# A change to a kernel

A Trainium2 kernel in Tile for eight cores. Each change is traced through the code before it is run; then its result is given, and at the end why.

## The inputs

From the reference program:

~~~python
kernel_name = 'mk_conv_seq_d2_conv_nchw512_r4_c5bf84'
~~~

The reference program's inputs, by name, type and shape, before any split over the cores:

~~~text
x: bfloat16 [8, 128, 32, 32]
L0_conv_ln1_g: bfloat16 [128]
L0_conv_ln1_b: bfloat16 [128]
L0_conv_in_w: bfloat16 [384, 128]
L0_conv_in_b: bfloat16 [384]
L0_conv_out_w: bfloat16 [128, 128]
L0_conv_out_b: bfloat16 [128]
L0_conv_ln2_g: bfloat16 [128]
L0_conv_ln2_b: bfloat16 [128]
L0_conv_fc1_w: bfloat16 [256, 128]
L0_conv_fc1_b: bfloat16 [256]
L0_conv_fc2_w: bfloat16 [128, 256]
L0_conv_fc2_b: bfloat16 [128]
L1_conv_wq: bfloat16 [64, 128]
L1_conv_bq: bfloat16 [64]
L1_conv_wk: bfloat16 [64, 128]
L1_conv_bk: bfloat16 [64]
L1_conv_wv: bfloat16 [64, 128]
L1_conv_bv: bfloat16 [64]
L1_conv_wo: bfloat16 [128, 64]
L1_conv_bo: bfloat16 [128]
~~~

## The kernel

This version passes the check below. Lines that stand in the diff are not repeated here, as marked.

~~~python
import ml_dtypes
import numpy as np
import concourse.bass as bass
from concourse import mybir
from concourse.libnrt import PhysicalAddress, get_dma_mask_from_physical, logical_to_physical_core_id
BF = mybir.dt.bfloat16
F32 = mybir.dt.float32
# ... lines 8 to 40 stand in the diff
        w_f1 = sb([128, 2, 128], BF, "w_f1")
        w_f2 = sb([128, 256], BF, "w_f2")
# ... lines 43 to 289 stand in the diff
                    base = arm.logical - r
                    dst = logical_to_physical_core_id(base + (r ^ 1), arm.node_id_4)
                    m = get_dma_mask_from_physical(arm.pa.phys, dst)
                    pa_ = PhysicalAddress.from_phys(dst, node_id=arm.node_id_4)
# ... lines 294 to 307 stand in the diff
                    base = arm.logical - r
                    dst = logical_to_physical_core_id(base, arm.node_id_4)
                    tot = 0
                    for q in range(1, 8):
                        src = logical_to_physical_core_id(base + q, arm.node_id_4)
                        m = get_dma_mask_from_physical(src, dst)
                        tot += bin(m).count("1")
                        if q == r:
                            pa_ = PhysicalAddress.from_phys(dst, node_id=arm.node_id_4)
# ... lines 317 to 339 stand in the diff
~~~

## The check

Each version is built for the chip and then run in the instruction-level simulator with its race detector on. The run must end, and the outputs must be finite and agree with the reference within bounds. A version can fail by a data race, a semaphore race, a deadlock, NaN or inf, wrong values, a read of memory that it has not written, or a refusal by the build. The simulator fills memory that was never written with NaN and refuses most reads of bytes that still belong to an earlier tile. Tile gives a tile its slot at its first write; tiles of one tag take their slots in the order in which the code first writes them, while other ready work may be reordered; a deadlock over slots is found when the kernel is built.

## Change 1, to the kernel above

~~~diff
--- before.py
+++ after.py
@@ -8,33 +8,51 @@
 ALU = mybir.AluOpType
 ACT = mybir.ActivationFunctionType
 ARMS = 256
-T = 512
+Q = 256
 def input_shard_spec():
     return {"x": (("core_a", "core_b"), None, "hbm", None)}
 def _constants():
-    c = np.zeros((128, 386), np.float32)
+    c = np.zeros((128, 388), np.float32)
     c[:, 0:128] = np.eye(128)
     c[:, 128:256] = np.eye(128) - 1.0 / 128
+    c[:, 256:384] = 1.0 / 128
     odd = (np.arange(128) // 16) % 2
-    c[:, 256] = 1 - odd
-    c[:, 257] = odd
-    c[:, 258] = 1.0 / 128
+    c[:, 384] = 1 - odd
+    c[:, 385] = odd
     return c.astype(ml_dtypes.bfloat16)
+class Chains:
+    def __init__(self):
+        self.free = {}
+        self.live = []
+    def add(self, gen, start):
+        self.live.append([start, len(self.live), gen])
+    def run(self):
+        while self.live:
+            self.live.sort(key=lambda c: (c[0], c[1]))
+            c = self.live[0]
+            try:
+                step = next(c[2])
+            except StopIteration:
+                self.live.pop(0)
+                continue
+            ready = c[0]
+            for eng, dur in step:
+                begin = max(c[0], self.free.get(eng, 0))
+                self.free[eng] = begin + dur
+                ready = max(ready, begin + dur)
+            c[0] = ready + 0.15
 def kernel(tc, ins, outs):
     nc = tc.nc
     out = outs[0]
     pe, act, dve, pool, sp = nc.tensor, nc.scalar, nc.vector, nc.gpsimd, nc.sync
-    with tc.sbuf_pool(name="w", bufs=1) as wp, tc.sbuf_pool(name="work", bufs=2) as wk, \
-            tc.psum_pool(name="ps", bufs=8) as psp:
+    with tc.sbuf_pool(name="w", bufs=1) as wp, tc.sbuf_pool(name="work", bufs=4) as wk, \
+            tc.psum_pool(name="ps", bufs=1) as psp:
         def sb(shape, dt, name, p=wp):
             return p.tile(shape, dt, name=name)
-        def bank(dt=F32, name="bk", cols=None):
-            return psp.tile([128, cols or (512 if dt == F32 else 1024)], dt, name=name, tag="b")
-        recv_a = sb([128, 2, 130], BF, "recv_a")
-        recv_o = sb([128, 2, 8, T], BF, "recv_o")
-        dve.memset(recv_o[:].rearrange("p a r t -> p (a r t)").bitcast(F32), 0.0)
-        x = sb([128, 2, T], BF, "x")
-        cst = sb([128, 386], BF, "cst")
+        def bank(dt=F32, name="bk"):
+            return psp.tile([128, 512 if dt == F32 else 1024], dt, name=name, tag="b", bufs=4)
+        x = sb([128, 2, 512], BF, "x")
+        cst = sb([128, 388], BF, "cst")
         w_in = sb([128, 3, 128], BF, "w_in")
         vecs = sb([128, 16], BF, "vecs")
         w_out = sb([128, 128], BF, "w_out")
@@ -43,247 +61,275 @@
         w_l = sb([64, 3, 128], BF, "w_l")
         w_lo = sb([128, 64], BF, "w_lo")
         v_l = sb([64, 4], BF, "v_l")
+        recv_a = sb([64, 2, 128], BF, "recv_a")
+        recv_o = sb([128, 2, 8, 512], BF, "recv_o")
         table = nc.inline_tensor(_constants(), name="own_consts")
-        sp.dma_start(out=x[:, 0, :], in_=ins["x"][0].rearrange("c h w -> c (h w)"))
-        act.dma_start(out=w_in[:], in_=ins["L0_conv_in_w"][:, :].rearrange("(k o) c -> o k c", k=3))
-        sp.dma_start(out=cst[:], in_=table[:, :])
         names = ["L0_conv_ln1_g", "L0_conv_ln1_b", "L0_conv_out_b", "L0_conv_ln2_g", "L0_conv_ln2_b", "L0_conv_fc2_b", "L1_conv_bo"]
         col = {n: i for i, n in enumerate(names)}
         def vec_dma(eng, n):
             i = col[n]
             eng.dma_start(out=vecs[:, i:i + 1], in_=ins[n][:].rearrange("(p o) -> p o", o=1))
-        vec_dma(act, "L0_conv_ln1_g")
+        act.dma_start(out=cst[:], in_=table[:, :])
+        sp.dma_start(out=x[:, 0, :], in_=ins["x"][0].rearrange("c h w -> c (h w)"))
+        act.dma_start(out=w_in[:], in_=ins["L0_conv_in_w"][:, :].rearrange("(k o) c -> o k c", k=3))
+        vec_dma(sp, "L0_conv_ln1_g")
+        sp.dma_start(out=vecs[:, 8:11], in_=ins["L0_conv_in_b"][:].rearrange("(k p) -> p k", p=128))
+        vec_dma(sp, "L0_conv_ln1_b")
         sp.dma_start(out=x[:, 1, :], in_=ins["x"][1].rearrange("c h w -> c (h w)"))
-        vec_dma(act, "L0_conv_ln1_b")
-        act.dma_start(out=vecs[:, 8:11], in_=ins["L0_conv_in_b"][:].rearrange("(k p) -> p k", p=128))
         sp.dma_start(out=w_out[:], in_=ins["L0_conv_out_w"][:, :])
+        sp.dma_start(out=w_f1[:], in_=ins["L0_conv_fc1_w"][:, :].rearrange("(k o) c -> o k c", k=2))
+        sp.dma_start(out=w_f2[:], in_=ins["L0_conv_fc2_w"][:, :])
+        vec_dma(sp, "L0_conv_ln2_g")
         vec_dma(sp, "L0_conv_out_b")
-        sp.dma_start(out=w_f1[:], in_=ins["L0_conv_fc1_w"][:, :].rearrange("(k o) c -> o k c", k=2))
-        vec_dma(sp, "L0_conv_ln2_g")
-        sp.dma_start(out=w_f2[:], in_=ins["L0_conv_fc2_w"][:, :])
         vec_dma(sp, "L0_conv_ln2_b")
         sp.dma_start(out=vecs[:, 11:13], in_=ins["L0_conv_fc1_b"][:].rearrange("(k p) -> p k", p=128))
         vec_dma(sp, "L0_conv_fc2_b")
-        for i, n in enumerate(["wq", "wk", "wv"]):
+        for i, n in enumerate(["wk", "wv", "wq"]):
             sp.dma_start(out=w_l[:, i, :], in_=ins["L1_conv_" + n][:, :])
         sp.dma_start(out=w_lo[:], in_=ins["L1_conv_wo"][:, :])
-        for i, n in enumerate(["bq", "bk", "bv"]):
+        for i, n in enumerate(["bk", "bv", "bq"]):
             sp.dma_start(out=v_l[:, i:i + 1], in_=ins["L1_conv_" + n][:].rearrange("(p o) -> p o", o=1))
         vec_dma(sp, "L1_conv_bo")
         ident = cst[:, 0:128]
         cmat = cst[:, 128:256]
-        inv_c = cst[:, 258:259]
+        avg = cst[:, 256:384]
+        flat = recv_o[:].rearrange("p a r t -> p (a r t)").bitcast(F32)
+        dve.memset(flat[:, 0:2200], 0.0)
+        pool.memset(flat[:, 2200:4096], 0.0)
         half_neg = sb([128, 4], F32, "half_neg")
         pool.memset(half_neg[:], -0.5)
-        v_sb = [sb([128, 8, 4, 18], BF, f"v_sb{j}") for j in range(2)]
-        for j in range(2):
-            pool.memset(v_sb[j][:], 1.0)
-        cc_ctx = tc.collective(replica_groups=[list(range(8))], shared_outs=[recv_a[:], recv_o[:]], sems=4)
-        with cc_ctx as cc:
-            mask = sb([128, 2], F32, "mask")
-            dve.tensor_copy(mask[:], cst[:, 256:258])
-            vf = sb([128, 16], F32, "vf")
-            dve.tensor_copy(vf[:, 0:1], vecs[:, 0:1])
-            gc1 = sb([128, 128], BF, "gc1")
-            dve.tensor_scalar(gc1[:], cmat, vf[:, 0:1], None, op0=ALU.mult)
+        v_sb = [sb([128, 4, 4, 18], BF, f"v_sb{u}") for u in range(4)]
+        for u in range(4):
+            pool.memset(v_sb[u][:, :, :, 16:18], 1.0)
+        warm = sb([128, 2], F32, "warm")
+        act.activation(warm[:, 0:1], half_neg[:, 0:1], ACT.Exp)
+        W = {}
+        def early_prep():
+            mask = W["mask"] = sb([128, 2], F32, "mask")
+            dve.tensor_copy(mask[:], cst[:, 384:386])
             pt = bank(BF, "pt")
             for k in range(3):
                 pe.transpose(pt[:, k * 128:(k + 1) * 128], w_in[:, k, :], ident)
+            yield ("PE", .4),
             in_t = sb([128, 384], BF, "in_t")
-            dve.tensor_copy(in_t[:], pt[:, 0:384])
+            act.activation(in_t[:, 0:256], pt[:, 0:256], ACT.Copy)
+            dve.tensor_copy(in_t[:, 256:384], pt[:, 256:384])
+            g1 = sb([128, 2], F32, "g1")
+            dve.tensor_copy(g1[:, 0:1], vecs[:, 0:1])
+            gc1 = sb([128, 128], BF, "gc1")
+            dve.tensor_scalar(gc1[:], cmat, g1[:, 0:1], None, op0=ALU.mult)
+            yield ("ACT", .27), ("DVE", .45)
             pw = bank(F32, "pw")
             pe.matmul(pw[:, 0:384], lhsT=gc1[:], rhs=in_t[:], start=True, stop=True)
-            wqk = sb([128, 256], BF, "wqk")
+            yield ("PE", .35),
+            wqk = W["wqk"] = sb([128, 256], BF, "wqk")
             act.activation(wqk[:], pw[:, 0:256], ACT.Copy)
-            wv = sb([128, 2, 4, 16], BF, "wv")
-            dve.tensor_copy(wv[:].rearrange("p h q d -> p q h d"), pw[:, 256:384].rearrange("p (q h d) -> p q h d", q=4, h=2))
+            wv = W["wv"] = sb([128, 2, 4, 16], BF, "wv")
+            act.activation(wv[:].rearrange("p h q d -> p q h d"), pw[:, 256:384].rearrange("p (q h d) -> p q h d", q=4, h=2), ACT.Copy)
+            yield ("ACT", .45),
             pb = bank(F32, "pb")
             pe.matmul(pb[:, 0:1], lhsT=in_t[:, 0:128], rhs=vecs[:, 1:2], start=True, stop=True)
             pe.matmul(pb[:, 1:2], lhsT=in_t[:, 256:384], rhs=vecs[:, 1:2], start=True, stop=True)
+            yield ("PE", .2),
             bq = sb([128, 1], F32, "bq")
             dve.tensor_tensor(bq[:], pb[:, 0:1], vecs[:, 8:9], op=ALU.add)
-            bqm = sb([128, 2], F32, "bqm")
+            bqm = W["bqm"] = sb([128, 2], F32, "bqm")
             dve.tensor_scalar(bqm[:], mask[:], bq[:], None, op0=ALU.mult)
-            bv = sb([128, 1], BF, "bv")
+            bv = W["bv"] = sb([128, 1], BF, "bv")
             dve.tensor_tensor(bv[:], pb[:, 1:2], vecs[:, 10:11], op=ALU.add)
-            def late_prep():
-                r = {}
-                pt2 = bank(BF, "pt2")
-                pe.transpose(pt2[:, 0:128], w_out[:], ident)
-                for k in range(2):
-                    pe.transpose(pt2[:, 128 + k * 128:256 + k * 128], w_f1[:, k, :], ident)
-                    pe.transpose(pt2[:, 384 + k * 128:512 + k * 128], w_f2[:, k * 128:(k + 1) * 128], ident)
-                pe.transpose(pt2[0:64, 640:768], w_lo[:], ident)
-                wot = sb([128, 128], BF, "wot")
-                act.activation(wot[:], pt2[:, 0:128], ACT.Copy)
-                f1t = sb([128, 256], BF, "f1t")
-                dve.tensor_copy(f1t[:], pt2[:, 128:384])
-                f2t = sb([128, 2, 128], BF, "f2t")
-                act.activation(f2t[:].rearrange("p k c -> p (k c)"), pt2[:, 384:640], ACT.Copy, scale=0.5)
-                lot = sb([64, 128], BF, "lot")
-                dve.tensor_copy(lot[:], pt2[0:64, 640:768])
-                dve.tensor_copy(vf[:, 3:4], vecs[:, 3:4])
-                gc2 = sb([128, 128], BF, "gc2")
-                dve.tensor_scalar(gc2[:], cmat, vf[:, 3:4], None, op0=ALU.mult)
-                p1 = bank(F32, "p1")
-                pe.matmul(p1[:, 0:1], lhsT=wot[:], rhs=bv[:], start=True, stop=True)
-                for k in range(2):
-                    pe.matmul(p1[:, 1 + k:2 + k], lhsT=f1t[:, k * 128:(k + 1) * 128], rhs=vecs[:, 4:5], start=True, stop=True)
-                bo = sb([128, 1], F32, "bo")
-                dve.tensor_tensor(bo[:], p1[:, 0:1], vecs[:, 2:3], op=ALU.add)
-                b1 = sb([128, 2], F32, "b1")
-                dve.tensor_tensor(b1[:], p1[:, 1:3], vecs[:, 11:13], op=ALU.add)
-                b1h = sb([128, 2], F32, "b1h")
-                dve.tensor_scalar(b1h[:], b1[:], 0.5, None, op0=ALU.mult)
-                b1b = sb([128, 2], BF, "b1b")
-                dve.tensor_copy(b1b[:], b1[:])
-                p2 = bank(F32, "p2")
-                for k in range(2):
-                    pe.matmul(p2[:, 0:128], lhsT=w_f1[:, k, :], rhs=f2t[:, k, :], start=k == 0, stop=k == 1)
-                r21 = sb([128, 128], BF, "r21")
-                act.activation(r21[:], p2[:, 0:128], ACT.Copy)
-                p3 = bank(F32, "p3")
-                pe.matmul(p3[:, 0:256], lhsT=gc2[:], rhs=f1t[:], start=True, stop=True)
-                pe.matmul(p3[:, 256:384], lhsT=gc2[:], rhs=r21[:], start=True, stop=True)
-                w1 = sb([128, 384], BF, "w1")
-                dve.tensor_copy(w1[:], p3[:, 0:384])
-                p4 = bank(F32, "p4")
-                for k in range(2):
-                    pe.matmul(p4[:, 0:1], lhsT=f2t[:, k, :], rhs=b1b[:, k:k + 1], start=k == 0, stop=k == 1)
-                b2 = sb([128, 1], F32, "b2")
-                dve.tensor_tensor(b2[:], p4[:, 0:1], vecs[:, 5:6], op=ALU.add)
-                p5 = bank(F32, "p5")
-                pe.matmul(p5[:, 0:128], lhsT=w_l[:, 1, :], rhs=w_l[:, 0, :], start=True, stop=True)
-                pe.matmul(p5[:, 128:256], lhsT=w_l[:, 2, :], rhs=lot[:], start=True, stop=True)
-                pe.matmul(p5[:, 256:257], lhsT=w_l[:, 1, :], rhs=v_l[:, 0:1], start=True, stop=True)
-                wkv = sb([128, 257], BF, "wkv")
-                act.activation(wkv[:, 0:128], p5[:, 0:128], ACT.Copy, scale=1.0 / 1024)
-                dve.tensor_copy(wkv[:, 128:256], p5[:, 128:256])
-                act.activation(wkv[:, 256:257], p5[:, 256:257], ACT.Copy, scale=1.0 / 1024)
-                p6 = bank(F32, "p6")
-                bk_b = v_l[:, 1:2].to_broadcast([64, 128])
-                bv_b = v_l[:, 2:3].to_broadcast([64, 128])
-                pe.matmul(p6[:, 0:128], lhsT=bk_b, rhs=w_l[:, 0, :], start=True, stop=True)
-                pe.matmul(p6[:, 128:256], lhsT=bv_b, rhs=lot[:], start=True, stop=True)
-                pe.matmul(p6[:, 256:257], lhsT=bk_b, rhs=v_l[:, 0:1], start=True, stop=True)
-                bkv = sb([128, 257], F32, "bkv")
-                act.activation(bkv[:, 0:128], p6[:, 0:128], ACT.Copy, scale=1.0 / 1024)
-                act.activation(bkv[:, 128:256], p6[:, 128:256], ACT.Copy)
-                act.activation(bkv[:, 256:257], p6[:, 256:257], ACT.Copy, scale=1.0 / 1024)
-                r.update(wot=wot, bo=bo, b1=b1, b1h=b1h, w1=w1, f2t=f2t, b2=b2, wkv=wkv, bkv=bkv)
-                return r
-            def layernorm(src, name, windows=False):
-                xc = bank(F32, "xc" + name)
-                pe.matmul(xc[:], lhsT=cmat, rhs=src, start=True, stop=True)
-                sq = sb([128, T], BF, "sq", wk)
-                act.activation(sq[:], xc[:], ACT.Square)
-                pv = bank(F32, "pv" + name)
-                for k in range(4):
-                    pe.matmul(pv[:, k:k + 1], lhsT=sq[:, k * 128:(k + 1) * 128], rhs=inv_c, start=True, stop=True)
-                var = sb([128, 4], F32, "var", wk)
-                dve.tensor_scalar(var[:], pv[:, 0:4], 1e-5, None, op0=ALU.add)
-                rs = sb([128, 4], BF, "rs", wk)
-                pool.tensor_tensor(rs[:], var[:], half_neg[:], op=ALU.pow)
-                pr = bank(F32, "pr" + name)
-                for k in range(4):
-                    pe.matmul(pr[:, k * 128:(k + 1) * 128], lhsT=rs[:, k:k + 1].to_broadcast([128, 128]), rhs=ident, start=True, stop=True)
-                xr = sb([128, T], BF, "xr" + name, wk)
-                if windows:
-                    for a in range(2):
-                        c = slice(a * 256, (a + 1) * 256)
-                        dve.tensor_tensor(xr[:, c].rearrange("p (c i j) -> p i c j", c=4, i=8), pr[:, c].rearrange("p (i c j) -> p i c j", i=8, c=4),
-                                          src[:, c].rearrange("p (i c j) -> p i c j", i=8, c=4), op=ALU.mult)
-                else:
-                    dve.tensor_tensor(xr[:], pr[:], src, op=ALU.mult)
-                return xr
-            def win(ap, w):
-                return ap[:, w * 64:(w + 1) * 64]
-            def attention(j):
-                xr = layernorm(x[:, j, :], "1", True)
-                pq = bank(F32, "pq")
-                pe.matmul(pq[:], lhsT=wqk[:, 0:128], rhs=xr[:], start=True, stop=True)
-                pk = bank(F32, "pk")
-                pe.matmul(pk[:], lhsT=wqk[:, 128:256], rhs=xr[:], start=True, stop=True)
-                pvv = bank(F32, "pvv")
-                for w in range(8):
+            yield ("DVE", .25),
+        def late_prep():
+            pt2 = bank(BF, "pt2")
+            pe.transpose(pt2[:, 0:128], w_out[:], ident)
+            for k in range(2):
+                pe.transpose(pt2[:, 128 + k * 128:256 + k * 128], w_f1[:, k, :], ident)
+                pe.transpose(pt2[:, 384 + k * 128:512 + k * 128], w_f2[:, k * 128:(k + 1) * 128], ident)
+            yield ("PE", .5),
+            wt = sb([128, 384], BF, "wt")
+            act.activation(wt[:], pt2[:, 0:384], ACT.Copy)
+            f2t = W["f2t"] = sb([128, 2, 128], BF, "f2t")
+            act.activation(f2t[:].rearrange("p k c -> p (k c)"), pt2[:, 384:640], ACT.Copy, scale=0.5)
+            wot = W["wot"] = wt[:, 0:128]
+            f1t = wt[:, 128:384]
+            yield ("ACT", .65),
+            g2 = sb([128, 2], F32, "g2")
+            pool.tensor_copy(g2[:, 0:1], vecs[:, 3:4])
+            gc2 = sb([128, 128], BF, "gc2")
+            dve.tensor_scalar(gc2[:], cmat, g2[:, 0:1], None, op0=ALU.mult)
+            p1 = bank(F32, "p1")
+            pe.matmul(p1[:, 0:1], lhsT=wot, rhs=W["bv"][:], start=True, stop=True)
+            for k in range(2):
+                pe.matmul(p1[:, 1 + k:2 + k], lhsT=f1t[:, k * 128:(k + 1) * 128], rhs=vecs[:, 4:5], start=True, stop=True)
+            for k in range(2):
+                pe.matmul(p1[:, 128:256], lhsT=w_f1[:, k, :], rhs=f2t[:, k, :], start=k == 0, stop=k == 1)
+            yield ("PE", .5), ("DVE", .15)
+            bo = W["bo"] = sb([128, 1], F32, "bo")
+            dve.tensor_tensor(bo[:], p1[:, 0:1], vecs[:, 2:3], op=ALU.add)
+            b1 = W["b1"] = sb([128, 2], F32, "b1")
+            dve.tensor_tensor(b1[:], p1[:, 1:3], vecs[:, 11:13], op=ALU.add)
+            r21 = sb([128, 128], BF, "r21")
+            dve.tensor_copy(r21[:], p1[:, 128:256])
+            b1h = W["b1h"] = sb([128, 2], F32, "b1h")
+            pool.tensor_scalar(b1h[:], b1[:], 0.5, None, op0=ALU.mult)
+            b1b = sb([128, 2], BF, "b1b")
+            pool.tensor_copy(b1b[:], b1[:])
+            yield ("DVE", .35),
+            p3 = bank(F32, "p3")
+            pe.matmul(p3[:, 0:256], lhsT=gc2[:], rhs=f1t, start=True, stop=True)
+            pe.matmul(p3[:, 256:384], lhsT=gc2[:], rhs=r21[:], start=True, stop=True)
+            for k in range(2):
+                pe.matmul(p3[:, 384:385], lhsT=f2t[:, k, :], rhs=b1b[:, k:k + 1], start=k == 0, stop=k == 1)
+            yield ("PE", .5),
+            w1 = W["w1"] = sb([128, 384], BF, "w1")
+            act.activation(w1[:], p3[:, 0:384], ACT.Copy)
+            b2 = W["b2"] = sb([128, 1], F32, "b2")
+            dve.tensor_tensor(b2[:], p3[:, 384:385], vecs[:, 5:6], op=ALU.add)
+            yield ("ACT", .4), ("DVE", .07)
+        def l1_prep():
+            pt = bank(BF, "ptl")
+            pe.transpose(pt[0:64, 0:128], w_lo[:], ident)
+            pe.transpose(pt[:, 128:192], w_l[:, 0, :], cst[0:64, 0:64])
+            yield ("PE", .2),
+            lot = sb([64, 128], BF, "lot")
+            dve.tensor_copy(lot[:], pt[0:64, 0:128])
+            wkv = W["wkv"] = sb([128, 192], BF, "wkv")
+            dve.tensor_copy(wkv[:, 0:64], pt[:, 128:192])
+            yield ("DVE", .35),
+            p5 = bank(F32, "p5")
+            pe.matmul(p5[:, 0:128], lhsT=w_l[:, 1, :], rhs=lot[:], start=True, stop=True)
+            pe.matmul(p5[:, 128:192], lhsT=v_l[:, 0:1].to_broadcast([64, 128]), rhs=cst[0:64, 0:64], start=True, stop=True)
+            pe.matmul(p5[:, 192:320], lhsT=v_l[:, 1:2].to_broadcast([64, 128]), rhs=lot[:], start=True, stop=True)
+            yield ("PE", .3),
+            dve.tensor_copy(wkv[:, 64:192], p5[:, 0:128])
+            bkv = W["bkv"] = sb([128, 2, 192], BF, "bkv")
+            act.activation(bkv[:, 0, :], p5[:, 128:320], ACT.Copy)
+            pool.tensor_copy(bkv[:, 1, :], bkv[:, 0, :])
+            yield ("DVE", .2), ("ACT", .2)
+        def layernorm(src, name, windows):
+            xc = bank(F32, "xc")
+            pe.matmul(xc[:, 0:Q], lhsT=cmat, rhs=src, start=True, stop=True)
+            yield ("PE", .22),
+            sq = sb([128, Q], BF, "sq", wk)
+            act.activation(sq[:], xc[:, 0:Q], ACT.Square)
+            yield ("ACT", .27),
+            pv = bank(F32, "pv")
+            for k in range(2):
+                pe.matmul(pv[:, k:k + 1], lhsT=sq[:, k * 128:(k + 1) * 128], rhs=avg[:, 0:1], start=True, stop=True)
+            yield ("PE", .2),
+            var = sb([128, 2], F32, "var", wk)
+            dve.tensor_scalar(var[:], pv[:, 0:2], 1e-5, None, op0=ALU.add)
+            yield ("DVE", .07),
+            rs = sb([128, 2], BF, "rs", wk)
+            pool.tensor_tensor(rs[:], var[:], half_neg[:, 0:2], op=ALU.pow)
+            yield ("POOL", .65),
+            pr = bank(F32, "pr")
+            for k in range(2):
+                pe.matmul(pr[:, k * 128:(k + 1) * 128], lhsT=rs[:, k:k + 1].to_broadcast([128, 128]), rhs=ident, start=True, stop=True)
+            yield ("PE", .25),
+            xr = sb([128, Q], BF, "xr" + name, wk)
+            if windows:
+                dve.tensor_tensor(xr[:].rearrange("p (c i j) -> p i c j", c=4, i=8), pr[:, 0:Q].rearrange("p (i c j) -> p i c j", i=8, c=4),
+                                  src.rearrange("p (i c j) -> p i c j", i=8, c=4), op=ALU.mult)
+            else:
+                dve.tensor_tensor(xr[:], pr[:, 0:Q], src, op=ALU.mult)
+            yield ("DVE", .33),
+            return xr
+        Y = [sb([128, 512], BF, f"y{j}") for j in range(2)]
+        KV = [sb([128, 4, 192], BF, f"kv{j}") for j in range(2)]
+        def quarter(u):
+            j, a = u // 2, u % 2
+            src = x[:, j, a * Q:(a + 1) * Q]
+            xr = yield from layernorm(src, "1", True)
+            pqk = bank(F32, "pqk")
+            for k in range(2):
+                pe.matmul(pqk[:, k * Q:(k + 1) * Q], lhsT=W["wqk"][:, k * 128:(k + 1) * 128], rhs=xr[:], start=True, stop=True)
+            pvv = bank(F32, "pvv")
+            for w in range(4):
+                for h in range(2):
+                    pe.matmul(pvv[64 * h:64 * h + 64, w * 64:(w + 1) * 64], lhsT=xr[:, w * 64:(w + 1) * 64],
+                              rhs=W["wv"][:, h, :, :].rearrange("p q d -> p (q d)"), start=True, stop=True)
+            yield ("PE", .7),
+            mask, bqm = W["mask"], W["bqm"]
+            qe = sb([128, 2, Q], BF, "qe", wk)
+            ks = sb([128, Q], BF, "ks", wk)
+            act.activation(qe[:, 0, :], pqk[:, 0:Q], ACT.Identity, bias=bqm[:, 0:1], scale=mask[:, 0:1])
+            act.activation(ks[:], pqk[:, Q:2 * Q], ACT.Copy)
+            dve.tensor_scalar(qe[:, 1, :], pqk[:, 0:Q], mask[:, 1:2], bqm[:, 1:2], op0=ALU.mult, op1=ALU.add)
+            dve.tensor_copy(v_sb[u][:, :, :, 0:16], pvv[:, 0:Q].rearrange("p (w q d) -> p w q d", w=4, q=4))
+            yield ("ACT", .65), ("DVE", .8)
+            sc = psp.tile([128, 4, 512], F32, name="sc", tag="sc", bufs=1)
+            for w in range(4):
+                for h in range(2):
+                    for p in range(4):
+                        r = slice(32 * p, 32 * p + 32)
+                        c = slice(w * 64, (w + 1) * 64)
+                        pe.matmul(sc[64 * h:64 * h + 64, p, c], lhsT=ks[r, c], rhs=qe[r, h, c], start=True, stop=True)
+            yield ("PE", .4),
+            pr = sb([128, 4, Q], BF, "probs", wk)
+            act.activation(pr[:], sc[:, :, 0:Q], ACT.Exp, scale=0.25)
+            yield ("ACT", .92),
+            for w in range(4):
+                for p in range(4):
                     for h in range(2):
-                        pe.matmul(pvv[64 * h:64 * h + 64, w * 64:(w + 1) * 64], lhsT=win(xr[:], w),
-                                  rhs=wv[:, h, :, :].rearrange("p q d -> p (q d)"), start=True, stop=True)
-                qe = sb([128, 2, T], BF, "qe", wk)
-                act.activation(qe[:, 0, :], pq[:], ACT.Identity, bias=bqm[:, 0:1], scale=mask[:, 0:1])
-                dve.tensor_scalar(qe[:, 1, :], pq[:], mask[:, 1:2], bqm[:, 1:2], op0=ALU.mult, op1=ALU.add)
-                ks = sb([128, T], BF, "ks", wk)
-                act.activation(ks[:], pk[:], ACT.Copy)
-                dve.tensor_copy(v_sb[j][:, :, :, 0:16], pvv[:].rearrange("p (w q d) -> p w q d", w=8, q=4))
-                sc = [bank(F32, f"sc{p}") for p in range(4)]
-                for w in range(8):
-                    for h in range(2):
-                        for p in range(4):
-                            r = slice(32 * p, 32 * p + 32)
-                            pe.matmul(sc[p][64 * h:64 * h + 64, w * 64:(w + 1) * 64], lhsT=win(ks[r, :], w),
-                                      rhs=win(qe[r, h, :], w), start=True, stop=True)
-                pr = sb([128, 4, T], BF, "probs", wk)
-                for p in range(4):
-                    act.activation(pr[:, p, :], sc[p][:], ACT.Exp, scale=0.25)
-                po = [bank(F32, f"po{h}") for h in range(2)]
-                for w in range(8):
-                    for p in range(4):
-                        for h in range(2):
-                            c0 = ((w // 2) * 4 + p) * 17
-                            r = slice(64 * h, 64 * h + 64)
-                            pe.matmul(po[h][64 * (w % 2):64 * (w % 2) + 64, c0:c0 + 17], lhsT=pr[r, p, w * 64:(w + 1) * 64],
-                                      rhs=v_sb[j][r, w, p, 0:17], start=True, stop=True)
-                rz = sb([128, 2, 16], F32, "rz", wk)
-                os_ = sb([128, 4, 4, 2, 16], BF, "os", wk)
-                for h in range(2):
-                    v = po[h][:, 0:272].rearrange("p (k q) -> p k q", q=17)
-                    dve.reciprocal(rz[:, h, :], v[:, :, 16])
-                    dve.tensor_tensor(os_[:, :, :, h, :].rearrange("p k q d -> p (k q) d"), v[:, :, 0:16],
-                                      rz[:, h, :].unsqueeze(2).to_broadcast([128, 16, 16]), op=ALU.mult)
-                return os_
-            def rest(j, os_, w):
-                pot = bank(BF, "pot")
-                for k in range(4):
-                    pe.transpose(pot[:, k * 128:(k + 1) * 128], os_[:, k].rearrange("p q h d -> p (q h d)"), ident)
-                ot = sb([128, T], BF, "ot", wk)
-                act.activation(ot[:], pot[:, 0:T], ACT.Copy)
-                py = bank(F32, "py")
-                for a in range(2):
-                    pe.matmul(py[:, a * 256:(a + 1) * 256].rearrange("p (i c j) -> p c i j", i=8, c=4), lhsT=w["wot"][:],
-                              rhs=ot[:, a * 256:(a + 1) * 256].rearrange("p (c i j) -> p c i j", i=8, c=4), start=True, stop=True)
-                y1 = sb([128, T], BF, "y1", wk)
-                dve.scalar_tensor_tensor(y1[:], py[:], w["bo"][:], x[:, j, :], op0=ALU.add, op1=ALU.add)
-                yr = layernorm(y1[:], "2")
-                hs = []
-                for k in range(2):
-                    ph = bank(F32, f"ph{k}")
-                    pe.matmul(ph[:], lhsT=w["w1"][:, k * 128:(k + 1) * 128], rhs=yr[:], start=True, stop=True)
-                    th = sb([128, T], F32, f"th{k}", wk)
-                    act.activation(th[:], ph[:], ACT.Tanh, bias=w["b1h"][:, k:k + 1], scale=0.5)
-                    ht = sb([128, T], BF, f"ht{k}", wk)
-                    dve.scalar_tensor_tensor(ht[:], ph[:], w["b1"][:, k:k + 1], th[:], op0=ALU.add, op1=ALU.mult)
-                    hs.append(ht)
-                pf = bank(F32, "pf")
-                pe.matmul(pf[:], lhsT=w["w1"][:, 256:384], rhs=yr[:], start=True, stop=False)
-                for k in range(2):
-                    pe.matmul(pf[:], lhsT=w["f2t"][:, k, :], rhs=hs[k][:], start=False, stop=k == 1)
-                y = sb([128, T], BF, f"y{j}")
-                dve.scalar_tensor_tensor(y[:], pf[:], w["b2"][:], y1[:], op0=ALU.add, op1=ALU.add)
-                kv = sb([128, 4, 258], BF, "kv", wk)
-                for g in range(4):
-                    pkv = bank(F32, "pkv")
-                    pe.matmul(pkv[:, 0:257], lhsT=y[:, g * 128:(g + 1) * 128], rhs=w["wkv"][:], start=True, stop=True)
-                    dve.tensor_tensor(kv[:, g, 0:257], pkv[:, 0:257], w["bkv"][:], op=ALU.add)
-                pa = bank(F32, "pa")
-                pab = bank(F32, "pab")
-                for g in range(4):
-                    pe.matmul(pa[:, 0:128], lhsT=kv[:, g, 0:128], rhs=kv[:, g, 128:256], start=g == 0, stop=g == 3)
-                    pe.matmul(pab[:, 0:1], lhsT=kv[:, g, 128:256], rhs=kv[:, g, 256:257], start=g == 0, stop=g == 3)
-                a = sb([128, 130], BF, f"a{j}")
-                dve.tensor_copy(a[:, 0:128], pa[:, 0:128])
-                dve.tensor_copy(a[:, 128:129], pab[:, 0:1])
-                dve.memset(a[:, 129:130], 0.0)
-                return y, a
+                        c0 = ((w // 2) * 4 + p) * 17
+                        r = slice(64 * h, 64 * h + 64)
+                        pe.matmul(sc[64 * (w % 2):64 * (w % 2) + 64, h, c0:c0 + 17], lhsT=pr[r, p, w * 64:(w + 1) * 64],
+                                  rhs=v_sb[u][r, w, p, 0:17], start=True, stop=True)
+            yield ("PE", .45),
+            rz = sb([128, 2, 8], F32, "rz", wk)
+            os_ = sb([128, 2, 4, 2, 16], BF, "os", wk)
+            po = sc[:, 0:2, 0:136].rearrange("p h (k q) -> p h k q", q=17)
+            dve.reciprocal(rz[:], po[:, :, :, 16])
+            dve.tensor_tensor(os_[:].rearrange("p k q h d -> p h (k q) d"), po[:, :, :, 0:16],
+                              rz[:].unsqueeze(3).to_broadcast([128, 2, 8, 16]), op=ALU.mult)
+            yield ("DVE", .53),
+            pot = bank(BF, "pot")
+            for k in range(2):
+                pe.transpose(pot[:, k * 128:(k + 1) * 128], os_[:, k].rearrange("p q h d -> p (q h d)"), ident)
+            yield ("PE", .2),
+            ot = sb([128, Q], BF, "ot", wk)
+            act.activation(ot[:], pot[:, 0:Q], ACT.Copy)
+            yield ("ACT", .27),
+            py = bank(F32, "py")
+            pe.matmul(py[:, 0:Q].rearrange("p (i c j) -> p c i j", i=8, c=4), lhsT=W["wot"],
+                      rhs=ot[:].rearrange("p (c i j) -> p c i j", i=8, c=4), start=True, stop=False)
+            pe.matmul(py[:, 0:Q], lhsT=ident, rhs=src, start=False, stop=True)
+            yield ("PE", .4),
+            y1 = sb([128, Q], BF, "y1", wk)
+            act.activation(y1[:], py[:, 0:Q], ACT.Identity, bias=W["bo"][:])
+            yield ("ACT", .33),
+            yr = yield from layernorm(y1[:], "2", False)
+            ph = bank(F32, "ph")
+            for k in range(2):
+                pe.matmul(ph[:, k * Q:(k + 1) * Q], lhsT=W["w1"][:, k * 128:(k + 1) * 128], rhs=yr[:], start=True, stop=True)
+            yield ("PE", .4),
+            th = sb([128, 2, Q], F32, "th", wk)
+            ht = sb([128, 2, Q], BF, "ht", wk)
+            for k in range(2):
+                act.activation(th[:, k, :], ph[:, k * Q:(k + 1) * Q], ACT.Tanh, bias=W["b1h"][:, k:k + 1], scale=0.5)
+            yield ("ACT", .66),
+            for k in range(2):
+                dve.scalar_tensor_tensor(ht[:, k, :], ph[:, k * Q:(k + 1) * Q], W["b1"][:, k:k + 1], th[:, k, :], op0=ALU.add, op1=ALU.mult)
+            yield ("DVE", .8),
+            pf = bank(F32, "pf")
+            pe.matmul(pf[:, 0:Q], lhsT=W["w1"][:, 256:384], rhs=yr[:], start=True, stop=False)
+            pe.matmul(pf[:, 0:Q], lhsT=ident, rhs=y1[:], start=False, stop=False)
+            for k in range(2):
+                pe.matmul(pf[:, 0:Q], lhsT=W["f2t"][:, k, :], rhs=ht[:, k, :], start=False, stop=k == 1)
+            yield ("PE", .6),
+            y = Y[j][:, a * Q:(a + 1) * Q]
+            act.activation(y, pf[:, 0:Q], ACT.Identity, bias=W["b2"][:])
+            yield ("ACT", .33),
+            pkv = bank(F32, "pkv")
+            pe.matmul(pkv[:, 0:384], lhsT=avg, rhs=W["bkv"][:].rearrange("p g k -> p (g k)"), start=True, stop=False)
+            for g in range(2):
+                pe.matmul(pkv[:, g * 192:(g + 1) * 192], lhsT=y[:, g * 128:(g + 1) * 128], rhs=W["wkv"][:], start=False, stop=g == 1)
+            yield ("PE", .6),
+            dve.tensor_copy(KV[j][:, 2 * a:2 * a + 2, :], pkv[:, 0:384].rearrange("p (g k) -> p g k", g=2))
+            yield ("DVE", .47),
+        with tc.collective(replica_groups=[list(range(8))], shared_outs=[recv_a[:], recv_o[:]], sems=4) as cc:
+            fin = [sb([128, 512], BF, f"fin{j}") for j in range(2)]
+            ov = out.rearrange("(i two) c (h r) w -> two h c i (r w)", two=2, h=2)
             def exchange(j, a):
                 for arm in tc.SwitchCoreId([mybir.EngineType.Pool], n=ARMS):
                     r = arm.logical % 8
@@ -294,14 +340,6 @@
                     cc.remote_dma(recv_a[:, j, :], a[:], remote_sem=cc.sems[j], pid=pa_.pnc, routing_id=pa_.rid, dma_engine_mask=m)
                     back = get_dma_mask_from_physical(dst, arm.pa.phys)
                     cc.wait_inc(cc.sems[j], bin(back).count("1"), acquire=[recv_a[:, j, :]])
-            fin = [sb([128, T], BF, f"fin{j}") for j in range(2)]
-            def final(j, y, a):
-                pf = bank(F32, "pfin")
-                pe.matmul(pf[:], lhsT=a[:, 0:128], rhs=y[:], start=True, stop=False)
-                pe.matmul(pf[:], lhsT=recv_a[:, j, 0:128], rhs=y[:], start=False, stop=True)
-                b = sb([128, 1], F32, "fb", wk)
-                dve.scalar_tensor_tensor(b[:], a[:, 128:129], vecs[:, 6:7], recv_a[:, j, 128:129], op0=ALU.add, op1=ALU.add)
-                dve.scalar_tensor_tensor(fin[j][:], pf[:], b[:], y[:], op0=ALU.add, op1=ALU.add)
             def gather(j):
                 for arm in tc.SwitchCoreId([mybir.EngineType.Pool], n=ARMS):
                     r = arm.logical % 8
@@ -317,23 +355,62 @@
                             cc.remote_dma(recv_o[:, j, r, :], fin[j][:], remote_sem=cc.sems[2 + j], pid=pa_.pnc, routing_id=pa_.rid, dma_engine_mask=m)
                     if r == 0:
                         cc.wait_inc(cc.sems[2 + j], tot, acquire=[recv_o[:, j, 1:8, :]])
-            os0 = attention(0)
-            w = late_prep()
-            os1 = attention(1)
-            ov = out.rearrange("(i two) c (h r) w -> two h c i (r w)", two=2, h=2)
-            y0, a0 = rest(0, os0, w)
-            exchange(0, a0)
-            final(0, y0, a0)
-            gather(0)
-            y1, a1 = rest(1, os1, w)
-            exchange(1, a1)
-            final(1, y1, a1)
-            gather(1)
-            for j in range(2):
+            def half(j):
+                pa = bank(F32, "pa")
+                for g in range(4):
+                    pe.matmul(pa[0:64, 0:128], lhsT=KV[j][:, g, 0:64], rhs=KV[j][:, g, 64:192], start=g == 0, stop=g == 3)
+                yield ("PE", .4),
+                a = sb([64, 128], BF, f"a{j}")
+                dve.tensor_copy(a[:], pa[0:64, 0:128])
+                yield ("DVE", .2),
+                exchange(j, a)
+                yield ("POOL", 2.2),
+                pm = bank(F32, "pm")
+                for i, s in enumerate([a[:], recv_a[:, j, :]]):
+                    pe.matmul(pm[:, 0:128], lhsT=w_l[:, 2, :], rhs=s, start=i == 0, stop=i == 1)
+                for i, s in enumerate([a[:], recv_a[:, j, :]]):
+                    pe.matmul(pm[:, 128:129], lhsT=s, rhs=v_l[:, 2:3], start=i == 0, stop=i == 1)
+                yield ("PE", .3),
+                m = sb([128, 128], BF, f"m{j}")
+                act.activation(m[:], pm[:, 0:128], ACT.Copy, scale=1.0 / 1024)
+                b = sb([128, 1], F32, f"fb{j}")
+                dve.scalar_tensor_tensor(b[:], pm[:, 128:129], 1.0 / 1024, vecs[:, 6:7], op0=ALU.mult, op1=ALU.add)
+                yield ("ACT", .2),
                 for h in range(2):
-                    eng = sp if h == 0 else act
+                    c = slice(h * Q, (h + 1) * Q)
+                    pf = bank(F32, "pfin")
+                    pe.matmul(pf[:, 0:Q], lhsT=m[:], rhs=Y[j][:, c], start=True, stop=h == 1)
                     if h == 0:
-                        eng.dma_start(out=ov[j, 0][:, 0:1, :], in_=fin[j][:].unsqueeze(1))
-                        eng.dma_start(out=ov[j, 0][:, 1:4, :], in_=recv_o[:, j, 2::2, :])
+                        pe.matmul(pf[:, 0:Q], lhsT=ident, rhs=Y[j][:, c], start=False, stop=True)
+                        act.activation(fin[j][:, c], pf[:, 0:Q], ACT.Identity, bias=b[:])
                     else:
-                        eng.dma_start(out=ov[j, 1], in_=recv_o[:, j, 1::2, :])
+                        dve.scalar_tensor_tensor(fin[j][:, c], pf[:, 0:Q], b[:], Y[j][:, c], op0=ALU.add, op1=ALU.add)
+                yield ("PE", .6),
+                gather(j)
+                sp.dma_start(out=ov[j, 0][:, 0:1, :], in_=fin[j][:].unsqueeze(1))
+                sp.dma_start(out=ov[j, 0][:, 1:4, :], in_=recv_o[:, j, 2::2, :])
+                act.dma_start(out=ov[j, 1], in_=recv_o[:, j, 1::2, :])
+                yield ("POOL", 1),
+            def body(j):
+                done = [0]
+                def one(u):
+                    yield from quarter(u)
+                    done[0] += 1
+                return done, one
+            ch = Chains()
+            done = {}
+            def strand(u):
+                yield from quarter(u)
+                done[u] = True
+                if done.get(u ^ 1):
+                    yield from half(u // 2)
+            def prep():
+                yield from early_prep()
+                yield from late_prep()
+                yield from l1_prep()
+            ch.add(prep(), 0.0)
+            ch.add(strand(0), 0.05)
+            ch.add(strand(1), 0.5)
+            ch.add(strand(2), 2.0)
+            ch.add(strand(3), 4.0)
+            ch.run()
~~~

### Trace

**Step 1. Hunks in order.**
- Top: `Q = 256`. The constants grow to 388 columns, with `avg` at 256:384 and the masks at 384 and 385. `Chains` replays generators in order of a modelled time.
- Pools: `work` takes 4 slots. PSUM tag `b` has 4 banks and tag `sc` one tile `[128, 4, 512]` F32. `recv_a` becomes `[64, 2, 128]`.
- Loads: `w_l` and `v_l` are reordered to wk, wv, wq. The `recv_o` memset is split between two engines.
- Prep: three generators fill the dict `W`. `l1_prep` has new algebra.
- Compute: `quarter(u)` works on 256 columns. Residuals and the kv bias go through TensorE.
- Tail: `half(j)` does exchange, `pm`, `fin`, `gather` and the output DMAs.

**Step 2. Does any `W` key get read before it is set?**
Running `Chains`: prep at 0 goes to 0.55, strand 0 at 0.05 to 0.77, strand 1 at 0.5 to 0.99, prep 0.55 to 1.15, prep 1.15 to 1.65. The step at 1.65 sets `wqk` and `wv`; the step at 2.6 sets `bqm` and `bv`.
Strand 0 reaches `pqk` at about 3.87 and reads `bqm` at 4.84. `wot` is set at 3.89, `bo` and `b1h` at about 6.5, `w1` and `b2` at about 8.7, while strand 0 issues `po` only at 7.98 and `py` after 10. The five `l1_prep` steps follow prep's 8.7 mark, long before strand 0 ends its second layernorm and MLP. No KeyError arises.

**Step 3. PSUM space.**
Tag `b`: 4 × 2 KiB. `sc`: 4 × 512 × 4 = 8 KiB. That is 16 KiB per partition, all eight banks. Each `sc[.., p, c]` output stays in bank p.

**Step 4. Can the single `sc` slot or the four `b` slots lock?**
In code order strand 1 writes its `sc` at about 6.96, before strand 0's `po` matmuls at 7.98, so tile 1 is blocked when traced. What does releasing tile 0 need? Exp into `probs` (4 slots, 4 uses), `po` inside `sc` itself, then `reciprocal` and the `os_` multiply. None takes a `b` bank, and all are other work that may run ahead. `ks`, `qe` and `v_sb` come from `b` tiles earlier in the code.
For `b`: `xc` is freed by `sq`, `pv` by `var`, `pr` by `xr`, `pqk` and `pvv` by four copies, `ph` by `th` and `ht`, and `pf` and `pkv` by one copy each. None needs a later `b` tile. `sq` is used eight times in four slots; the fifth, in strand 0's second layernorm, comes after the earlier `pv` matmuls.
`pm` holds a bank across the exchange, which needs `a` on both cores. No cycle is found.

**Step 5. Do matmul groups in one bank clear each other?**
`pm` is the sharp case: group 0:128 adds `a`, then `recv_a`; then group 128:129 starts. If the second group's start, ready early, ran between the first group's two matmuls, the sum would be overwritten, since the Trainium skill's PSUM page says a starting matmul clears the whole bank's bits. Two TensorE instructions on one tensor's bank keep queue order, and the code writes the first group complete before the second. The same holds for `p1` (128:256 last) and `p3` (384 last).
`pkv`: the `avg` matmul starts 0:384 and sets all those bits, then each 192-column piece adds. `stop` on g=1 alone changes no arithmetic, because the last flag has no effect on hardware.
`py`: the strided start covers all 256 columns, then the identity matmul adds. These hold.

**Step 6. Row tiles and bank conflicts.**
Scores: rows 32p write bank p, so different row tiles use different banks. `po`: rows 64h write bank h, columns up to (4+3)·17+17 = 136. Between scores and `po` stands the Exp that reads all four banks, and `po` consumes its output.
`ptl` mixes K=128 and K=64 transposes, both starting at row 0, so they overlap in rows and are not separate row tiles. ScalarE and VectorE share `pt`, `pqk`, `p3` and `p5`; Tile serializes such pairs within a tensor.

**Step 7. Unwritten reads.**
`v_sb[u]`: columns 16:18 are memset, 0:16 copied, 0:17 read. `recv_o` flat is 4096 words: 0:2200 plus 2200:4096 covers it. `recv_a` is read only in `pm`, after `acquire=[recv_a[:, j, :]]`. `g1` and `g2` use only column 0. `KV[j]` gets groups 2a and 2a+1 from both strands before `half(j)`, guarded by `done.get(u ^ 1)`. `wkv` is filled 0:64 and 64:192, and `bkv` in both halves.

**Step 8. Operand legality.**
Pool touches `b1`, `vecs`, `bkv` and `var`, all SBUF. Each VectorE instruction has at most one PSUM tensor. `os_` viewed as `p h (k q) d` merges, since the k stride 128 equals 4·32; three free dims match the windowed layernorm. Exp reads [4, 256] over four banks, which the advanced-details page of the Trainium skill allows in one instruction.

**Step 9. Algebra of layer 1.**
`w_l[:, 0]` is wk: its transpose gives k in `kv[0:64]`. `w_l[:, 1]` is wv with `lot`: `kv[64:192]` is wo·v. The biases are `v_l` 0 and 1; `avg` times 128 equal rows returns the row. `pa` is Σ k (wo v)ᵀ, 64×128. `pm` is wqᵀ(a + recv_a), and column 128 is aᵀbq, since `v_l[:, 2]` is bq. The scale 1/1024 reaches both `m` and `b`. The residual comes from `ident` for h=0 and from the VectorE add for h=1. This agrees with the earlier wkᵀwq form.

**Step 10. Attention layout.**
Four windows of 64 per quarter; `os_` k = w//2, partition 64(w%2). After the transposes `ot` columns are w·64+t, the (c i j) order that `py` unpacks.

**Step 11. Exchange and gather.**
`recv_a[:, j, :]` and `a` are both 64×128. Semaphores are j and 2+j, counts from the masks as printed. The Pool order is the same on all cores; each sends before it waits. The `fin` halves both precede `gather(j)`. The internals of `remote_dma` are not printed; 64 partitions divide by 16.

**Step 12. Weighing.**
No fault was followed to an end. The riskiest new access is strand 1's write into the single `sc` slot, traced before strand 0's `po`; it closes because the chain through `dve.tensor_tensor(os_[:]...` takes no other scarce slot. Next is `pm` with two groups in one bank, closed by queue order. The forecast is a pass, with remaining doubt on slot scheduling.

Verdict before the run: it passes the check (chance of passing: 79 in 100).

### Result

The version passed the check.

## Why change 1 passed

A near version deadlocked:

~~~text
concourse.bass_interp.DeadlockException: Deadlock detected!
Tile y1_733 (needed by I-734, InstActivation from kernel.py::299) is waiting for a slot of tag 'y1' (without tag= or offset=, a tile's tag is its name) of pool 'work' (bufs=3); all of that tag's slots are held by y1_634, y1_650, y1_702.
If the tiles on a line above must be live at the same time, raise bufs= for their tag or give some of them another tag.
Core 0, ins I-743, InstMatmult from kernel.py::210 deadlocked waiting for instruction I-734, InstActivation from kernel.py::299 to complete in instruction I-743
[cut]
~~~

From that version to this one:

~~~diff
--- before.py
+++ after.py
@@ -46,5 +46,5 @@
     out = outs[0]
     pe, act, dve, pool, sp = nc.tensor, nc.scalar, nc.vector, nc.gpsimd, nc.sync
-    with tc.sbuf_pool(name="w", bufs=1) as wp, tc.sbuf_pool(name="work", bufs=3) as wk, \
+    with tc.sbuf_pool(name="w", bufs=1) as wp, tc.sbuf_pool(name="work", bufs=4) as wk, \
             tc.psum_pool(name="ps", bufs=1) as psp:
         def sb(shape, dt, name, p=wp):
~~~

The tightest place is the tag `y1` in pool `work`. Each of four strands writes one `y1`, and that tile stays live through the second layernorm, the MLP and `pe.matmul(pf[:, 0:Q], lhsT=ident, rhs=y1[:], start=False, stop=False)`. `Chains` interleaves the strands, so all four can be live at once. The line that keeps this right is `tc.sbuf_pool(name="work", bufs=4) as wk`.

The near version differs only in `bufs=3`. Its message shows `y1_634`, `y1_650` and `y1_702` holding every slot while `y1_733` waits, and matmul I-743 waits for the activation I-734 that writes it.

The message does not print the whole cycle. Counted from the diff, line 299 is the `y1` activation and line 210 is the `xc` matmul in `layernorm`. So I-743, which waits for I-734, is the fourth strand's `xc` matmul, which reads that `y1`. The holders are released only by their `pf` matmuls. A `pf` needs a `b` bank, and the tiles of tag `b` are first written in code order, so a `pf` written after that `xc` cannot go first. By the times of `Chains`, that `xc` is traced at about 17.45, while strand 0, the furthest ahead, reaches only `ph` at 17.70, so every `pf` is written after it. `pf` then waits for `xc`, `xc` for `y1_733`, and `y1_733` for `pf`.

With four slots the fourth `y1` needs no release. The deciding rules, slot at first write and code order within a tag, come from the check's text; the full `y1` slots come from the message.

The trace in hindsight. Step 4 asked the right question and closed `sc` and many `b` tiles, but it left out `py` and `y1`. `py` is freed only by the write of `y1`, whose slot is the one that ran out at `bufs=3`. The pass was therefore forecast without closing the tightest tag, and step 12 ranked `sc` as riskiest.

Step 2 is false in "The five `l1_prep` steps": the generator has four yields. Its modelled times recount correctly, and its conclusion stands.

Step 11 rested partly on the unprinted internals of `remote_dma`, and said so. Its "each sends before it waits" is wrong for `gather`, where core 0 sends nothing and only core 0 declares a wait. It also misplaces the wait: `cc.wait_inc` as called here only declares a coming count and holds no engine, and this core's later accesses to the `acquire=` buffers wait. The result settles the slot-scheduling doubt of step 12 for this build; it settles nothing about the chip.

To carry over. When a kernel is split into interleaved strands that share one tag, count for each tag how many tiles are live at once, starting with the longest-lived, and compare with `bufs`. Check whether the read that frees such a tile needs a PSUM slot queued behind the blocked strand.
